# A change to a kernel

A Trainium2 kernel in Tile for eight cores. Each change is traced through the code before it is run; then its result is given, and at the end why.

## The inputs

From the reference program:

~~~python
kernel_name = 'mk_conv_preact_d2_conv_nhwc256_r2_291665'
_drawn_inputs = setup_float32
def setup_float32(seed: int=0):
    np.random.seed(seed)
    _w = jnp.asarray
    def _rec_inputs():
        import jax
        import jax.numpy as jnp
        _gk = jax.random.key(0)
        x = 7.22e-05 + 1 * jax.random.normal(jax.random.fold_in(_gk, 1), (32, 32, 32, 128), jnp.float32)
        return x
    x = _rec_inputs()
    def _L0_conv_setup():
        import jax, jax.numpy as jnp
        import numpy as np
        B, V, H, CIN, S = (32, 32, 32, 128, 128)
        key = jax.random.key(0)
        k1, k2 = jax.random.split(key)
        x = jax.random.normal(k1, (B, V, H, CIN), dtype=jnp.float32)
        accumulators = jax.random.uniform(k2, (V, H, CIN, S), dtype=jnp.float32, minval=0.1, maxval=1.1)
        return {'x': x, 'accumulators': accumulators}
    _L0_conv_all = _L0_conv_setup()
    _L0_conv_in = {k: v for k, v in _L0_conv_all.items() if k in ('accumulators',)}
    del _L0_conv_all
    def _L1_conv_setup():
        import jax, jax.numpy as jnp
        import numpy as np
        NEG_SLOPE = 0.01
        LN_EPS = 1e-05
        L2_EPS = 1e-12
        key = jax.random.key(0)
        ks = jax.random.split(key, 8)
        B, T, N, C = (16, 32, 32, 128)
        local_feat = jax.random.normal(ks[0], (B, T, N, C), dtype=jnp.float32)
        global_feat = jax.random.normal(ks[1], (B, C), dtype=jnp.float32)
        pos = jax.random.normal(ks[2], (B, T * N, 3), dtype=jnp.float32)
        adj_w = jax.random.normal(ks[3], (C, C), dtype=jnp.float32) * (1.0 / np.sqrt(C))
        affine_w = jax.random.normal(ks[4], (C, C), dtype=jnp.float32) * np.sqrt(2.0 / C)
        affine_b = jnp.zeros((C,), dtype=jnp.float32)
        ln_g = jnp.ones((C,), dtype=jnp.float32)
        ln_b = jnp.zeros((C,), dtype=jnp.float32)
        return {'local_feat': local_feat, 'global_feat': global_feat, 'pos': pos, 'adj_w': adj_w, 'affine_w': affine_w, 'affine_b': affine_b, 'ln_g': ln_g, 'ln_b': ln_b}
    _L1_conv_all = _L1_conv_setup()
    _L1_conv_in = {k: v for k, v in _L1_conv_all.items() if k in ('global_feat', 'pos', 'adj_w', 'affine_w', 'affine_b', 'ln_g', 'ln_b')}
    del _L1_conv_all
    return {'x': x, 'L0_conv_accumulators': _L0_conv_in['accumulators'], 'L1_conv_global_feat': _L1_conv_in['global_feat'], 'L1_conv_pos': _L1_conv_in['pos'], 'L1_conv_adj_w': _L1_conv_in['adj_w'], 'L1_conv_affine_w': _L1_conv_in['affine_w'], 'L1_conv_affine_b': _L1_conv_in['affine_b'], 'L1_conv_ln_g': _L1_conv_in['ln_g'], 'L1_conv_ln_b': _L1_conv_in['ln_b']}
def setup_float32(seed=0):
    import zlib
    import numpy as np
    out = dict(_drawn_inputs(seed))
    spreads = {'L1_conv_affine_b': (0.0, 0.1), 'L1_conv_ln_g': (1.0, 0.2), 'L1_conv_ln_b': (0.0, 0.1)}
    factors = {}
    for name, (base, spread) in spreads.items():
        noise = np.random.default_rng([zlib.crc32(name.encode()), seed]).standard_normal(out[name].shape)
        drawn = base * np.exp(spread * noise) if base else spread * noise
        out[name] = jnp.asarray(drawn.astype(out[name].dtype))
    for name, factor in factors.items():
        out[name] = (out[name] * factor).astype(out[name].dtype)
    return out
def setup_inputs():
    return {k: jnp.asarray(v).astype(jnp.bfloat16) for k, v in setup_float32(0).items()}
~~~

## The kernel

This version passes the check below.

~~~python
import numpy as np
from concourse import mybir
import concourse.bass as bass
from concourse.libnrt import PhysicalAddress
from concourse.replica_groups import get_dma_mask_from_physical, logical_to_physical_core_id
BF = mybir.dt.bfloat16
F = mybir.dt.float32
ALU = mybir.AluOpType
ACT = mybir.ActivationFunctionType
AX = mybir.AxisListType
ENG = mybir.EngineType
G8 = [list(range(8))]
LN5 = 1.6094379124341003
LN2 = 0.6931471805599453
def input_shard_spec():
    a = ("core_a", "core_b", "hbm")
    return {
        "x": (None, a, None, None),
        "L0_conv_accumulators": (a, None, None, None),
    }
def kernel(tc, ins, outs):
    nc = tc.nc
    x_d = ins["x"][:, :, :, :]
    acc_d = ins["L0_conv_accumulators"][:, :, :, :]
    out_d = outs[0][:, :, :, :].rearrange("b h w c -> (b h w) c")
    pid = nc.sync.partition_id()
    nc.scalar.preload_act_table_set("natural_log_exp_and_others")
    from contextlib import ExitStack
    es = ExitStack()
    with es:
        const = es.enter_context(tc.sbuf_pool(name="const", bufs=1))
        main = es.enter_context(tc.sbuf_pool(name="main", bufs=1))
        work = es.enter_context(tc.sbuf_pool(name="work", bufs=2))
        gpool = es.enter_context(tc.sbuf_pool(name="gpool", bufs=3))
        epool = es.enter_context(tc.sbuf_pool(name="epool", bufs=4))
        xt = main.tile([128, 32, 128], BF, name="xt")
        xv = x_d.rearrange("b v h c -> (b v) h c")
        for k in range(4):
            nc.sync.dma_start(out=xt[:, 8 * k:8 * k + 8, :], in_=xv[:, 8 * k:8 * k + 8, :])
        accv = acc_d.rearrange("v (q two) (k j) s -> (two k) v q (j s)", two=2, j=2)
        acc = [main.tile([128, 4, 4, 256], BF, name="acc%d" % i) for i in range(4)]
        W = const.tile([128, 128], BF, name="W")
        Aw = const.tile([128, 128], BF, name="Aw")
        vecs = const.tile([128, 3, 128], BF, name="vecs")
        bcol = const.tile([128, 1], BF, name="bcol")
        nc.sync.dma_start(out=bcol[:], in_=ins["L1_conv_affine_b"][:].rearrange("(d o) -> d o", o=1))
        nc.sync.dma_start(out=W[:], in_=ins["L1_conv_adj_w"][:, :])
        nc.sync.dma_start(out=Aw[:], in_=ins["L1_conv_affine_w"][:, :])
        for i, n in enumerate(("L1_conv_ln_g", "L1_conv_ln_b")):
            nc.sync.dma_start(out=vecs[:, i + 1, :], in_=ins[n][:].partition_broadcast(128))
        acc_loads = []
        for i in range(4):
            for v in range(4):
                acc_loads.append(nc.sync.dma_start(out=acc[i][:, v], in_=accv[:, v, 4 * i:4 * i + 4]))
        def block_ones(t, cols, step_p, step_c, width, val):
            nc.gpsimd.memset(t, val)
            nc.gpsimd.affine_select(out=t, in_=t, compare_op=ALU.is_ge, fill=0.0, base=0,
                                    pattern=[[-step_c, cols]], channel_multiplier=step_p)
            nc.gpsimd.affine_select(out=t, in_=t, compare_op=ALU.is_ge, fill=0.0, base=width - 1,
                                    pattern=[[step_c, cols]], channel_multiplier=-step_p)
        bsel = const.tile([128, 32], BF, name="bsel")
        block_ones(bsel[:], 32, 1, 4, 4, 2.0 ** -12)
        ident = const.tile([128, 128], BF, name="ident")
        nc.gpsimd.memset(ident[:], 0.0)
        nc.gpsimd.affine_select(out=ident[:], in_=ident[:], compare_op=ALU.not_equal, fill=1.0, base=0,
                                pattern=[[-1, 128]], channel_multiplier=1)
        bselT = const.tile([32, 128], F, name="bselT")
        nc.gpsimd.memset(bselT[:], 1.0)
        nc.gpsimd.affine_select(out=bselT[:], in_=bselT[:], compare_op=ALU.is_ge, fill=0.0, base=0,
                                pattern=[[1, 128]], channel_multiplier=-4)
        nc.gpsimd.affine_select(out=bselT[:], in_=bselT[:], compare_op=ALU.is_ge, fill=0.0, base=3,
                                pattern=[[-1, 128]], channel_multiplier=4)
        cen = const.tile([128, 128], BF, name="cen")
        nc.gpsimd.memset(cen[:], -1.0 / 128)
        nc.gpsimd.affine_select(out=cen[:], in_=cen[:], compare_op=ALU.not_equal, fill=127.0 / 128, base=0,
                                pattern=[[-1, 128]], channel_multiplier=1)
        gavg = const.tile([128, 32, 4], F, name="gavg")
        nc.gpsimd.memset(gavg[:], 0.25)
        nc.gpsimd.affine_select(out=gavg[:], in_=gavg[:], compare_op=ALU.is_ge, fill=0.0, base=0,
                                pattern=[[-4, 32], [0, 4]], channel_multiplier=1)
        nc.gpsimd.affine_select(out=gavg[:], in_=gavg[:], compare_op=ALU.is_ge, fill=0.0, base=3,
                                pattern=[[4, 32], [0, 4]], channel_multiplier=-1)
        ones = const.tile([128, 1], BF, name="ones")
        nc.gpsimd.memset(ones[:], 1.0)
        epsb = const.tile([128, 1], F, name="epsb")
        nc.gpsimd.memset(epsb[:], 1e-5)
        rnb = const.tile([128, 1], F, name="rnb")
        nc.gpsimd.memset(rnb[:], 20 * LN2 + 0.5 * LN5)
        sb_ = const.tile([128, 1], F, name="sb_")
        nc.gpsimd.memset(sb_[:], -12 * LN2)
        esel = const.tile([128, 32, 64], BF, name="esel")
        nid = const.tile([128, 32], BF, name="nid")
        nc.gpsimd.tensor_scalar(nid[:], ident[:, 0:32], -1.0, None, op0=ALU.mult)
        nc.gpsimd.tensor_copy(esel[:], nid[:].rearrange("p (h o) -> p h o", o=1).broadcast_to([128, 32, 64]))
        e_t = [main.tile([128, 4, 4, 33], BF, name="e%d" % i) for i in range(3)]
        for t in e_t:
            nc.gpsimd.memset(t[:, :, :, 32:33], 1.0)
        rhs2 = const.tile([128, 256], BF, name="rhs2")
        bcB = const.tile([128, 4, 128], BF, name="bcB")
        hs = [main.tile([128, 8, 129], BF, name="hs%d" % i) for i in range(2)]
        for t in hs:
            nc.gpsimd.memset(t[:, :, 128:129], 1.0)
        zt = const.tile([128, 128], BF, name="zt")
        nc.vector.memset(zt[:], 0.0)
        def warm(pool, n, **kw):
            d = pool.tile([128, 512], F, name="warm", **kw)
            for _ in range(n):
                nc.tensor.matmul(d[:], lhsT=zt[:, 0:128], rhs=zt.rearrange("p (o f) -> p o f", o=1).broadcast_to([128, 4, 128]), start=True, stop=True, skip_group_check=True)
        mxs = [const.tile([128, 128], BF, name="mx%d" % i) for i in range(2)]
        mTs = [const.tile([128, 128], BF, name="mT%d" % i) for i in range(2)]
        for t in mxs:
            nc.gpsimd.memset(t[:], 0.0)
        MR = [slice(0, 8), slice(8, 32)]
        x2 = main.tile([128, 32, 128], BF, name="x2")
        xs = x2
        def xs_scale(ch):
            sl = slice(8 * ch, 8 * ch + 8)
            nc.vector.tensor_tensor(xs[:, sl, :], xt[:, sl, :], ssx[:, 0:1, :].broadcast_to([128, 8, 128]), op=ALU.mult)
        def xs_shift(ch):
            sl = slice(8 * ch, 8 * ch + 8)
            nc.vector.tensor_tensor(xs[:, sl, :], xs[:, sl, :], ssx[:, 1:2, :].broadcast_to([128, 8, 128]), op=ALU.add)
        ps0 = ExitStack()
        ps = ps0.enter_context(tc.psum_pool(name="psL0", bufs=2))
        def weights():
            wc = ps.tile([128, 2, 512], F, name="wc", tag="pt")
            nc.tensor.matmul(wc[:, 0, 0:128], lhsT=Aw[:], rhs=cen[:], start=True, stop=True)
            nc.tensor.matmul(wc[:, 1, 0:128], lhsT=bcol[:].broadcast_to([128, 128]), rhs=cen[:], start=True, stop=True)
            nc.scalar.copy(rhs2[:, 0:128], wc[:, 0, 0:128])
            nc.scalar.copy(bcB[:, 0, :], wc[:, 1, 0:128])
            for i in range(1, 4):
                nc.gpsimd.tensor_copy(bcB[:, i, :], bcB[:, 0, :])
            nc.gpsimd.tensor_copy(rhs2[:, 128:256], W[:])
        with tc.manual_schedule(engines={ENG.PE, ENG.DVE}):
            warm(ps, 6, tag="yp")
            s1 = ps.tile([32, 2, 128], F, name="s1", tag="R")
            s2 = ps.tile([32, 2, 128], F, name="s2", tag="R")
            xm = main.tile([128, 32, 32], BF, name="xm")
            xm1 = main.tile([128, 32, 32, 2], BF, name="xm1")
            for k in range(4):
                xk = xt[:, 8 * k:8 * k + 8, :]
                x2k = x2[:, 8 * k:8 * k + 8, :]
                nc.vector.tensor_tensor(x2k, xk, xk, op=ALU.mult)
                for h in range(8):
                    f = dict(start=(k == 0 and h == 0), stop=(k == 3 and h == 7), skip_group_check=True)
                    nc.tensor.matmul(s1[:, 0], lhsT=bsel[:], rhs=xt[:, 8 * k + h], **f)
                for h in range(8):
                    f = dict(start=(k == 0 and h == 0), stop=(k == 3 and h == 7), skip_group_check=True)
                    nc.tensor.matmul(s2[:, 0], lhsT=bsel[:], rhs=x2[:, 8 * k + h], **f)
            for k in range(2):
                xk = xt[:, 16 * k:16 * k + 16, :].rearrange("p h (g i) -> p (h g) i", i=4)
                xmk = xm1[:, 16 * k:16 * k + 16].rearrange("p h g i -> p (h g) i")
                nc.vector.tensor_tensor(xmk, xk[:, :, 0:2], xk[:, :, 2:4], op=ALU.max)
            st = const.tile([32, 64], F, name="st")
            nc.vector.tensor_reduce(st[:, 0:32], s1[:, 0].rearrange("b (g i) -> b g i", i=4), axis=AX.X, op=ALU.add)
            nc.vector.tensor_reduce(st[:, 32:64], s2[:, 0].rearrange("b (g i) -> b g i", i=4), axis=AX.X, op=ALU.add)
            weights()
            warm(ps, 11, tag="yp")
            sg = const.tile([32, 8, 64], F, name="sg")
            with tc.collective(replica_groups=G8, shared_outs=[sg[:]], sems=1) as cc:
                inc = cc.remote_dma_broadcast_einops(sg[:], st[:], remote_sem=cc.sems[0], repeat="R p f -> S p R f")
                cc.wait_inc(cc.sems[0], inc, acquire=[sg[:]])
            for k in range(2):
                xmk = xm1[:, 16 * k:16 * k + 16].rearrange("p h g i -> p (h g) i")
                nc.vector.tensor_tensor(xm[:, 16 * k:16 * k + 16].rearrange("p h g -> p (h g)"), xmk[:, :, 0], xmk[:, :, 1], op=ALU.max)
            mv = const.tile([32, 64], F, name="mv")
            red = nc.vector.tensor_reduce(mv[:], sg.rearrange("b r f -> b f r"), axis=AX.X, op=ALU.add)
            for d in acc_loads[4:]:
                tc.add_manual_dep(d.ins, red.ins.name, mybir.DependencyInfo(mybir.DependencyClass.Sync, mybir.DependencyReason.DATA))
            ss = const.tile([32, 64], F, name="ss")
            tmp = const.tile([32, 32], F, name="tmp")
            nc.vector.tensor_tensor(tmp[:], mv[:, 0:32], mv[:, 0:32], op=ALU.mult)
            nc.vector.tensor_tensor(tmp[:], mv[:, 32:64], tmp[:], op=ALU.subtract)
            nc.vector.tensor_scalar(tmp[:], tmp[:], 0.0, 1e-5, op0=ALU.max, op1=ALU.add)
            nc.scalar.activation(tmp[:], tmp[:], ACT.Ln)
            nc.scalar.activation(ss[:, 0:32], tmp[:], ACT.Exp, scale=-0.5)
            nc.vector.scalar_tensor_tensor(ss[:, 32:64], mv[:, 0:32], -1.0, ss[:, 0:32], op0=ALU.mult, op1=ALU.mult)
            sse = ps.tile([128, 64], F, name="sse", tag="yp")
            nc.tensor.matmul(sse[:], lhsT=bselT[:], rhs=ss[:], start=True, stop=True)
            ssc = const.tile([128, 2, 32], BF, name="ssc")
            nc.vector.tensor_copy(ssc[:], sse.rearrange("p (t g) -> p t g", t=2))
            ssx = const.tile([128, 2, 128], BF, name="ssx")
            nc.vector.tensor_copy(ssx.rearrange("p t (g i) -> p (t g) i", i=4),
                                  ssc.rearrange("p t (g i) -> p (t g) i", i=1).broadcast_to([128, 64, 4]))
            def m_part(i):
                x_ = xm[:, MR[i], :]
                n = MR[i].stop - MR[i].start
                nc.vector.tensor_tensor(x_, x_, ssc[:, 0:1, :].broadcast_to([128, n, 32]), op=ALU.mult)
                nc.vector.tensor_tensor(x_, x_, ssc[:, 1:2, :].broadcast_to([128, n, 32]), op=ALU.add)
                nc.vector.tensor_reduce(mxs[i][:, MR[i]], x_, axis=AX.X, op=ALU.max)
                mtp = ps.tile([128, 128], BF, name="mtp%d" % i, tag="R")
                nc.tensor.transpose(mtp[:], mxs[i][:], ident[:])
                return mtp
            mtp = m_part(0)
            xs_scale(0)
            nc.vector.tensor_copy(mTs[0][:], mtp[:])
            xs_shift(0)
        Y = main.tile([128, 4, 8, 128], BF, name="Y")
        x1 = [main.tile([128, 8, 128], BF, name="x1_%d" % i) for i in range(4)]
        bst = main.tile([128, 4, 4, 6], F, name="bst")
        def bn(b, ch):
            nc.vector.bn_stats(bst[:, b, ch, :], Y[:, ch].rearrange("p r (b f) -> p r b f", b=4)[:, :, b, :])
        with tc.collective(replica_groups=G8, shared_outs=[Y[:]], sems=4) as cc, ps0:
            def l0_exp(u):
                ch, u2 = divmod(u, 2)
                et = e_t[u % 3]
                yp = ps.tile([128, 2, 2, 128], F, name="yp")
                for q in range(2):
                    h0 = 4 * u + 2 * q
                    nc.tensor.matmul(yp[:, q], lhsT=esel[:, h0:h0 + 2, :].rearrange("p h k -> p (h k)"), rhs=mTs[min(ch, 1)].rearrange("p (o f) -> p o f", o=1).broadcast_to([128, 2, 128]),
                                     start=(q == 0), stop=False, skip_group_check=True)
                    for j in range(2):
                        nc.tensor.matmul(yp[:, q, j], lhsT=xs[:, h0:h0 + 2, :].rearrange("p h (k j) -> p j (h k)", j=2)[:, j],
                                         rhs=ident[:], start=False, stop=True, skip_group_check=True)
                nc.scalar.activation(et.rearrange("p a v b -> p a b v")[:, :, 0:32, :],
                                     yp.rearrange("p q j (b v) -> p (q j) b v", v=4), ACT.Exp)
            def l0_out(u):
                ch, u2 = divmod(u, 2)
                et = e_t[u % 3]
                pt = ps.tile([128, 2, 512], F, name="pt")
                for q in range(2):
                    for v in range(4):
                        sl0 = (4 * q + v) * 33
                        for j in range(2):
                            for ab in range(2):
                                nc.tensor.matmul(pt[:, ab, sl0:sl0 + 33],
                                                 lhsT=acc[ch][64 * ab:64 * ab + 64, v, 2 * u2 + q, 128 * j:128 * j + 128],
                                                 rhs=et[64 * ab:64 * ab + 64, 2 * q + j, v, :],
                                                 start=(j == 0), stop=(j == 1), skip_group_check=True)
                R = ps.tile([128, 4, 128], F, name="R")
                for hh in range(4):
                    h = 4 * u + hh
                    nc.tensor.matmul(R[:, hh], lhsT=xt[:, h, :], rhs=ident[:], start=(hh == 0), stop=False, skip_group_check=True)
                    nc.tensor.matmul(R[:, hh], lhsT=ident[:, h:h + 1].broadcast_to([128, 128]), rhs=mTs[min(ch, 1)][:], start=False, stop=True, skip_group_check=True)
                L = work.tile([128, 4, 4, 33], F, name="L")
                nc.scalar.activation(L.rearrange("p (q a) v b -> p a q (v b)", a=2), pt[:, :, 0:264].rearrange("p a (q f) -> p a q f", q=2), ACT.Ln)
                T = work.tile([128, 4, 4, 32], F, name="T")
                nc.gpsimd.tensor_tensor(T.rearrange("p h v b -> p (h v) b"), L.rearrange("p h v b -> p (h v) b")[:, :, 0:32],
                                        L.rearrange("p h v b -> p (h v) b")[:, :, 32:33].broadcast_to([128, 16, 32]), op=ALU.subtract)
                xo = x1[ch].rearrange("p s (b v j) -> p j v (s b)", b=4, v=4)[:, 4 * u2:4 * u2 + 4]
                nc.vector.tensor_tensor(xo, T[:], R.rearrange("p h (b v) -> p h v b", v=4), op=ALU.add)
                if u2 == 1:
                    inc = cc.remote_dma_broadcast_einops(Y[:, ch], x1[ch][:], remote_sem=cc.sems[ch], rearrange="R P S F -> S P R F")
                    incs.append(inc)
            incs = []
            def arrived(ch):
                cc.wait_inc(cc.sems[ch], incs[ch], acquire=[Y[:, ch]])
            with tc.manual_schedule(engines={ENG.PE, ENG.DVE}):
                l0_exp(0)
                l0_exp(1)
                mtp = m_part(1)
                xs_scale(1)
                nc.vector.tensor_copy(mTs[1][:], mtp[:])
                xs_shift(1)
                for u in range(8):
                    if 0 < u < 7:
                        l0_exp(u + 1)
                    l0_out(u)
                    if u in (0, 2):
                        xs_scale(u // 2 + 2)
                        xs_shift(u // 2 + 2)
                    if u == 4:
                        arrived(0)
                        for b in range(4):
                            bn(b, 0)
                warm(ps, 14, tag="yp")
                for ch in (1, 2):
                    arrived(ch)
                    for b in range(4):
                        bn(b, ch)
                arrived(3)
                bn(0, 3)
        gat = [main.tile([128, 8, 512], BF, name="gat%d" % i) for i in range(8)]
        obs = [main.tile([128, 4, 128], BF, name="ob%d" % i) for i in range(8)]
        gm = const.tile([128, 4, 4], F, name="gm")
        m2 = const.tile([128, 4, 2], F, name="m2")
        bag = const.tile([128, 4, 2], F, name="bag")
        nmr = const.tile([128, 4], F, name="nmr")
        with tc.collective(replica_groups=G8, shared_outs=[t[:] for t in gat], sems=10) as cc, \
                tc.psum_pool(name="psS", bufs=2, reuse_waits="tile") as psS, \
                tc.psum_pool(name="psU", bufs=2, reuse_waits="tile") as psU, \
                tc.psum_pool(name="psM", bufs=2, reuse_waits="tile") as psM:
            def gn_a(b0, b1):
                n = b1 - b0
                for b in range(b0, b1):
                    nc.vector.bn_aggr(bag[:, b], bst[:, b])
                a = slice(b0, b1)
                if n == 1:
                    nc.vector.scalar_tensor_tensor(bag[:, b0, 1:2], bag[:, b0, 0:1], bag[:, b0, 0:1], bag[:, b0, 1:2], op0=ALU.mult, op1=ALU.add)
                else:
                    nc.vector.tensor_tensor(m2[:, a, 0], bag[:, a, 0], bag[:, a, 0], op=ALU.mult)
                    nc.vector.tensor_tensor(bag[:, a, 1], m2[:, a, 0], bag[:, a, 1], op=ALU.add)
            def gn_b(b0, b1, fill=()):
                n = b1 - b0
                a = slice(b0, b1)
                gp = psM.tile([128, n, 2], F, name="gp", tag="misc")
                nc.tensor.matmul(gp.rearrange("p b t -> p (b t)"), lhsT=gavg.rearrange("p a b -> p (a b)"),
                                 rhs=bag[:, a, :].rearrange("p b t -> p (b t)"), start=True, stop=True)
                for b in fill:
                    bn(b, 3)
                nc.vector.tensor_copy(gm[:, a, 0:2], gp[:])
                if n == 1:
                    nc.vector.scalar_tensor_tensor(gm[:, a, 2], gm[:, a, 0], gm[:, b0, 0:1], gm[:, a, 1], op0=ALU.mult, op1=ALU.subtract)
                else:
                    nc.vector.tensor_tensor(gm[:, a, 2], gm[:, a, 0], gm[:, a, 0], op=ALU.mult)
                    nc.vector.tensor_tensor(gm[:, a, 2], gm[:, a, 2], gm[:, a, 1], op=ALU.subtract)
                nc.vector.tensor_scalar(gm[:, a, 2], gm[:, a, 2], 0.0, -1.0, op0=ALU.min, op1=ALU.mult)
                nc.scalar.activation(gm[:, a, 3], gm[:, a, 2], ACT.Ln, bias=epsb[:])
                nc.scalar.activation(gm[:, a, 3], gm[:, a, 3], ACT.Exp, scale=-0.5)
            def gn_c(b0, b1):
                a = slice(b0, b1)
                nc.vector.scalar_tensor_tensor(nmr[:, a], gm[:, a, 0], -1.0, gm[:, a, 3], op0=ALU.mult, op1=ALU.mult)
            st_ = [dict() for _ in range(4)]
            def pro_g(b):
                g = gpool.tile([128, 4, 8, 32], BF, name="g")
                nc.vector.tensor_scalar(g[:], Y.rearrange("p a r (b f) -> p a r b f", b=4)[:, :, :, b, :],
                                        gm[:, b, 3:4], nmr[:, b:b + 1], op0=ALU.mult, op1=ALU.add)
                gf = g.rearrange("p a r f -> p (a r f)")
                g2 = work.tile([128, 1024], BF, name="g2")
                (nc.vector if b < 2 else nc.gpsimd).tensor_tensor(g2[:], gf, gf, op=ALU.mult)
                q = work.tile([128, 8, 128], BF, name="q")
                st_[b].update(gf=gf, g2=g2, q=q)
            def pro_x(b):
                xc = main.tile([128, 1024], BF, name="xc%d" % b)
                for ch in range(4):
                    nc.gpsimd.tensor_copy(xc.rearrange("p (r v ch j) -> p ch r v j", ch=4, v=4, j=8)[:, ch],
                                          Y[:, ch].rearrange("p r (b v j) -> p r b v j", b=4, v=4)[:, :, b])
                st_[b].update(xc=xc)
            def pro_n(b):
                nq = psM.tile([128, 8], F, name="nq", tag="misc")
                g2 = st_[b]["g2"]
                for i in range(8):
                    nc.tensor.matmul(nq[:, i:i + 1], lhsT=g2[:, 128 * i:128 * i + 128], rhs=ones[:], start=True, stop=True, skip_group_check=True)
                rn = work.tile([128, 8], F, name="rn")
                nc.vector.tensor_scalar(rn[:], nq[:], 1e-24, None, op0=ALU.max)
                nc.scalar.activation(rn[:], rn[:], ACT.Ln, scale=2.0 ** 40)
                nc.scalar.activation(rn[:], rn[:], ACT.Exp, scale=-0.5, bias=rnb[:])
                st_[b].update(rn=rn)
            def mm4(b, a, t, w):
                gf = st_[b]["gf"]
                for k in range(4):
                    i = 4 * a + k
                    nc.tensor.matmul(t[:, k], lhsT=gf[:, 128 * i:128 * i + 128], rhs=rhs2[:, 128 * w:128 * w + 128], start=True, stop=True, skip_group_check=True)
            def h_evac(b, a, t):
                nc.vector.tensor_tensor(hs[b % 2][:, 4 * a:4 * a + 4, 0:128], t, bcB[:], op=ALU.add)
            def q_evac(b, a, t):
                q, rn = st_[b]["q"], st_[b]["rn"]
                nc.vector.tensor_tensor(q[:, 4 * a:4 * a + 4, :], t,
                                        rn[:, 4 * a:4 * a + 4].rearrange("p (i o) -> p i o", o=1).broadcast_to([128, 4, 128]), op=ALU.mult)
            def pro_h(b, a):
                t = psM.tile([128, 4, 128], F, name="hp", tag="misc")
                mm4(b, a, t, 0)
                h_evac(b, a, t[:])
            def pro_qm(b, a):
                t = psM.tile([128, 4, 128], F, name="qp", tag="misc")
                mm4(b, a, t, 1)
                q_evac(b, a, t[:])
            def qT_mm(b, i, qT):
                nc.tensor.transpose(qT[:, i], st_[b]["q"][:, i], ident[:])
            def pro_first():
                b = 0
                ht = psU.tile([128, 2, 4, 128], F, name="ht", tag="u")
                q0 = psU.tile([128, 4, 128], F, name="q0", tag="u")
                q1 = psS.tile([128, 4, 128], F, name="q1", tag="S")
                for a in range(2):
                    mm4(b, a, ht[:, a], 0)
                mm4(b, 0, q0, 1)
                h_evac(b, 0, ht[:, 0])
                pro_n(b)
                mm4(b, 1, q1, 1)
                warm(psS, 4, tag="S")
                q_evac(b, 0, q0[:])
                for i in range(4, 8):
                    nc.scalar.activation(st_[0]["q"][:, i, :], q1[:, i - 4], ACT.Copy, scale=st_[0]["rn"][:, i:i + 1])
                h_evac(b, 1, ht[:, 1])
                pro_q(0)
            def pro_q(b):
                qT = psM.tile([128, 8, 128], BF, name="qT", tag="misc")
                for i in range(8):
                    qT_mm(b, i, qT)
                qn = work.tile([128, 8, 128], BF, name="qn")
                nc.vector.tensor_copy(qn[:], qT[:])
                st_[b].update(qf=qn.rearrange("d i f -> d (i f)").rearrange("d (ch rv j) -> d j rv ch", ch=4, j=8))
            us, Es = {}, {}
            def core_s(k):
                un, i = divmod(k, 8)
                b, hf = divmod(un, 2)
                S = psS.tile([128, 512], F, name="S")
                nc.tensor.matmul(S[:], lhsT=st_[b]["gf"][:, 128 * i:128 * i + 128], rhs=st_[b]["qf"][:, 4 * hf:4 * hf + 4], start=True, stop=True)
                E = epool.tile([128, 512], BF, name="E")
                nc.scalar.activation(E[:], S[:], ACT.Exp, scale=st_[b]["rn"][:, i:i + 1])
                Es[k] = E
            def core_av(k):
                un, i = divmod(k, 8)
                if i == 0:
                    us[un] = psU.tile([128, 2, 512], F, name="u")
                u, E = us[un], Es.pop(k)
                for jj in range(4):
                    c0 = (jj % 2) * 129
                    nc.tensor.matmul(u[:, jj // 2, c0:c0 + 129], lhsT=E[:, 128 * jj:128 * jj + 128], rhs=hs[(un // 2) % 2][:, i, :],
                                     start=(i == 0 and jj % 2 == 0), stop=(i == 7), skip_group_check=True)
            ts_ = {}
            def post_a(un):
                u = us.pop(un)
                u4 = u[:, :, 0:258].rearrange("p a (c f) -> p a c f", c=2)
                sm = work.tile([128, 3, 4], F, name="sm")
                nc.scalar.activation(sm[:, 0].rearrange("p (a c) -> p a c", a=2), u4[:, :, :, 128], ACT.Square, scale=1e-5 ** 0.5)
                ust = work.tile([128, 4, 6], F, name="ust")
                uag = work.tile([128, 4, 2], F, name="uag")
                for jj in range(4):
                    nc.vector.bn_stats(ust[:, jj], u4[:, jj // 2, jj % 2, 0:128])
                for jj in range(4):
                    nc.vector.bn_aggr(uag[:, jj], ust[:, jj])
                nc.vector.tensor_tensor(sm[:, 1], uag[:, :, 1], sm[:, 0], op=ALU.add)
                nc.scalar.activation(sm[:, 2], sm[:, 1], ACT.Ln, scale=2.0 ** -24)
                nc.scalar.activation(sm[:, 2], sm[:, 2], ACT.Exp, scale=-0.5, bias=sb_[:])
                ts_[un] = (u4, sm)
            def post_t(un):
                u4, sm = ts_[un]
                t = work.tile([128, 4, 128], BF, name="t")
                nc.vector.tensor_tensor(t.rearrange("p (a c) f -> p a c f", a=2), u4[:, :, :, 0:128],
                                        sm[:, 2].rearrange("p (a c o) -> p a c o", a=2, o=1).broadcast_to([128, 2, 2, 128]), op=ALU.mult)
                nc.gpsimd.tensor_tensor(t[:], t[:], vecs[:, 1:2, :].broadcast_to([128, 4, 128]), op=ALU.mult)
                nc.gpsimd.tensor_tensor(t[:], t[:], vecs[:, 2:3, :].broadcast_to([128, 4, 128]), op=ALU.add)
                ts_[un] = t
            def post_b(un):
                b, hf = divmod(un, 2)
                t = ts_.pop(un)
                t2 = work.tile([128, 4, 128], BF, name="t2")
                nc.vector.scalar_tensor_tensor(t2[:], t[:], 0.01, t[:], op0=ALU.mult, op1=ALU.max)
                ym = psM.tile([128, 4, 128], BF, name="ym", tag="misc")
                for jj in range(4):
                    nc.tensor.transpose(ym[:, jj], st_[b]["xc"].rearrange("p (t j) -> p j t", j=8)[:, 4 * hf + jj], ident[:])
                nc.vector.tensor_tensor(obs[un][:], t2[:], ym[:], op=ALU.add)
            def send(un, cols=(0, 512), sems=None, groups=((1, 2, 3, 4, 5, 6, 7),)):
                b, hf = divmod(un, 2)
                c0, c1 = cols
                sems = sems or [un]
                obf = obs[un].rearrange("p j c -> p (j c)")[:, c0:c1]
                for arm in tc.SwitchCoreId([ENG.Pool], n=128):
                    r = arm.logical % 8
                    root = arm.logical - r
                    d = logical_to_physical_core_id(root, 0)
                    if r == 0:
                        if un == 0:
                            cc.wait_entry_barrier(synchronizes=[t_[:] for t_ in gat])
                        for sem, grp in zip(sems, groups):
                            n_inc = sum(bin(get_dma_mask_from_physical(logical_to_physical_core_id(root + k, 0), d)).count("1") for k in grp)
                            cc.wait_inc(cc.sems[sem], n_inc, acquire=[gat[un][:, grp[0]:grp[-1] + 1, c0:c1]])
                    else:
                        dst = PhysicalAddress.from_phys(d)
                        sem = next(s_ for s_, grp in zip(sems, groups) if r in grp)
                        cc.remote_dma(gat[un][:, r, c0:c1], obf, remote_sem=cc.sems[sem], pid=dst.pnc, routing_id=dst.rid,
                                      dma_engine_mask=get_dma_mask_from_physical(arm.pa.phys, d))
                ov = out_d.rearrange("(r b p f) c -> p r b (f c)", r=8, b=4, f=8)[:, :, b, 512 * hf + c0:512 * hf + c1]
                nc.sync.dma_start(out=ov[:, 0], in_=obf, cond=(pid == 0))
                for grp in groups:
                    g0, g1 = grp[0], grp[-1] + 1
                    nc.sync.dma_start(out=ov[:, g0:g1], in_=gat[un][:, g0:g1, c0:c1], cond=(pid == 0))
            def pre_last():
                ym = psM.tile([128, 4, 128], BF, name="ym", tag="misc")
                for jj in range(4):
                    nc.tensor.transpose(ym[:, jj], st_[3]["xc"].rearrange("p (t j) -> p j t", j=8)[:, 4 + jj], ident[:])
                ts_["ym"] = ym
            def post_last():
                un = 7
                u = us.pop(un)
                ym = ts_.pop("ym")
                u4 = u[:, :, 0:258].rearrange("p a (c f) -> p a c f", c=2)
                sm = work.tile([128, 3, 4], F, name="sm")
                nc.scalar.activation(sm[:, 0].rearrange("p (a c) -> p a c", a=2), u4[:, :, :, 128], ACT.Square, scale=1e-5 ** 0.5)
                ust = work.tile([128, 4, 6], F, name="ust")
                uag = work.tile([128, 4, 2], F, name="uag")
                for a in range(2):
                    h = slice(2 * a, 2 * a + 2)
                    for jj in (2 * a, 2 * a + 1):
                        nc.vector.bn_stats(ust[:, jj], u4[:, a, jj % 2, 0:128])
                    for jj in (2 * a, 2 * a + 1):
                        nc.vector.bn_aggr(uag[:, jj], ust[:, jj])
                    nc.vector.tensor_tensor(sm[:, 1, h], uag[:, h, 1], sm[:, 0, h], op=ALU.add)
                    nc.scalar.activation(sm[:, 2, h], sm[:, 1, h], ACT.Ln, scale=2.0 ** -24)
                    nc.scalar.activation(sm[:, 2, h], sm[:, 2, h], ACT.Exp, scale=-0.5, bias=sb_[:])
                for a in range(2):
                    h = slice(2 * a, 2 * a + 2)
                    t = work.tile([128, 2, 128], BF, name="tl")
                    nc.vector.tensor_tensor(t[:], u4[:, a, :, 0:128], sm[:, 2, h].rearrange("p (c o) -> p c o", o=1).broadcast_to([128, 2, 128]), op=ALU.mult)
                    nc.vector.tensor_tensor(t[:], t[:], vecs[:, 1:2, :].broadcast_to([128, 2, 128]), op=ALU.mult)
                    nc.vector.tensor_tensor(t[:], t[:], vecs[:, 2:3, :].broadcast_to([128, 2, 128]), op=ALU.add)
                    t2 = work.tile([128, 2, 128], BF, name="tl2")
                    nc.vector.scalar_tensor_tensor(t2[:], t[:], 0.01, t[:], op0=ALU.mult, op1=ALU.max)
                    nc.vector.tensor_tensor(obs[un][:, h], t2[:], ym[:, h], op=ALU.add)
                    if a == 0:
                        send(7, (0, 256), [7])
                    else:
                        send(7, (256, 512), [8, 9], ((1, 2, 3, 4), (5, 6, 7)))
            inj = []
            def at(k, f, *a):
                inj.append((k, f, a))
            for un in range(7):
                o = 8 * (un + 1)
                at(o, post_a, un)
                at(o + 2 + un % 2 * 0.5, post_t, un)
                at(o + (9.5 if un < 6 else 5.5), post_b, un)
                at(o + (10 if un < 6 else 6), send, un)
            for b in range(1, 4):
                o = 16 * (b - 1)
                if b > 1:
                    at(o - 9.6, pro_g, b)
                    at(o + 3, pro_x, b)
                at(o + (5 if b == 1 else 3), pro_n, b)
                at(o + 4, pro_h, b, 0)
                at(o + 5, pro_h, b, 1)
                at(o + 6.5, pro_qm, b, 0)
                at(o + 7, pro_qm, b, 1)
                at(o + 9, pro_q, b)
            at(57, pre_last)
            at(64, post_last)
            at(1, gn_b, 1, 4)
            at(2, gn_c, 1, 4)
            at(2, pro_g, 1)
            at(2, pro_x, 1)
            inj.sort(key=lambda e: e[0])
            with tc.manual_schedule(engines={ENG.PE, ENG.DVE, ENG.Pool}):
                gn_a(0, 1)
                gn_b(0, 1, (1, 2))
                warm(psS, 6, tag="S")
                bn(3, 3)
                gn_c(0, 1)
                pro_g(0)
                pro_first()
                core_s(0)
                core_s(1)
                gn_a(1, 4)
                pro_x(0)
                for k in range(64):
                    if k + 2 < 64:
                        core_s(k + 2)
                    core_av(k)
                    while inj and inj[0][0] < k + 1:
                        _, f, a = inj.pop(0)
                        f(*a)
                for _, f, a in inj:
                    f(*a)
~~~

## The check

Each version is built for the chip and then run in the instruction-level simulator with its race detector on. The run must end, and the outputs must be finite and agree with the reference within bounds. A version can fail by a data race, a semaphore race, a deadlock, NaN or inf, wrong values, a read of memory that it has not written, or a refusal by the build. The simulator fills memory that was never written with NaN and refuses most reads of bytes that still belong to an earlier tile. Tile gives a tile its slot at its first write; tiles of one tag take their slots in the order in which the code first writes them, while other ready work may be reordered; a deadlock over slots is found when the kernel is built.

## Change 1, to the kernel above

~~~diff
--- before.py
+++ after.py
@@ -80,6 +80,8 @@
                                 pattern=[[-4, 32], [0, 4]], channel_multiplier=1)
         nc.gpsimd.affine_select(out=gavg[:], in_=gavg[:], compare_op=ALU.is_ge, fill=0.0, base=3,
                                 pattern=[[4, 32], [0, 4]], channel_multiplier=-1)
+        onesf = const.tile([128, 1], F, name="onesf")
+        nc.gpsimd.memset(onesf[:], 1.0)
         ones = const.tile([128, 1], BF, name="ones")
         nc.gpsimd.memset(ones[:], 1.0)
         epsb = const.tile([128, 1], F, name="epsb")
@@ -121,6 +123,24 @@
             nc.vector.tensor_tensor(xs[:, sl, :], xs[:, sl, :], ssx[:, 1:2, :].broadcast_to([128, 8, 128]), op=ALU.add)
         ps0 = ExitStack()
         ps = ps0.enter_context(tc.psum_pool(name="psL0", bufs=2))
+        flag = const.tile([1, 1], mybir.dt.int32, name="flag")
+        def bound():
+            sb = [const.tile([128, 128], BF, name="wm%d" % i) for i in range(2)]
+            prev = W
+            for i in range(3):
+                wp = ps.tile([128, 128], F, name="wp%d" % i, tag="pt")
+                nc.tensor.matmul(wp[:], lhsT=prev[:], rhs=prev[:], start=True, stop=True)
+                if i < 2:
+                    nc.scalar.copy(sb[i][:], wp[:])
+                    prev = sb[i]
+            ws = const.tile([128, 128], F, name="ws")
+            nc.scalar.activation(ws[:], wp[:], ACT.Square)
+            wr = const.tile([128, 1], F, name="wr")
+            wj = const.tile([128, 128], F, name="wj")
+            nc.scalar.activation(wj[:], ws[:], ACT.Copy, accum_out=wr[:])
+            wt = ps.tile([1, 1], F, name="wt", tag="pt")
+            nc.tensor.matmul(wt[:], lhsT=wr[:], rhs=onesf[:], start=True, stop=True)
+            nc.vector.tensor_scalar(flag[:], wt[:], 2.4 ** 16, None, op0=ALU.is_le)
         def weights():
             wc = ps.tile([128, 2, 512], F, name="wc", tag="pt")
             nc.tensor.matmul(wc[:, 0, 0:128], lhsT=Aw[:], rhs=cen[:], start=True, stop=True)
@@ -135,7 +155,7 @@
             s1 = ps.tile([32, 2, 128], F, name="s1", tag="R")
             s2 = ps.tile([32, 2, 128], F, name="s2", tag="R")
             xm = main.tile([128, 32, 32], BF, name="xm")
-            xm1 = main.tile([128, 32, 32, 2], BF, name="xm1")
+            xm1 = acc[3].rearrange("p a b c -> p (a b c)")[:, 0:2048].rearrange("p (h g i) -> p h g i", h=32, g=32)
             for k in range(4):
                 xk = xt[:, 8 * k:8 * k + 8, :]
                 x2k = x2[:, 8 * k:8 * k + 8, :]
@@ -258,6 +278,8 @@
                     if u in (0, 2):
                         xs_scale(u // 2 + 2)
                         xs_shift(u // 2 + 2)
+                    if u == 1:
+                        bound()
                     if u == 4:
                         arrived(0)
                         for b in range(4):
@@ -419,8 +441,9 @@
                 t = work.tile([128, 4, 128], BF, name="t")
                 nc.vector.tensor_tensor(t.rearrange("p (a c) f -> p a c f", a=2), u4[:, :, :, 0:128],
                                         sm[:, 2].rearrange("p (a c o) -> p a c o", a=2, o=1).broadcast_to([128, 2, 2, 128]), op=ALU.mult)
-                nc.gpsimd.tensor_tensor(t[:], t[:], vecs[:, 1:2, :].broadcast_to([128, 4, 128]), op=ALU.mult)
-                nc.gpsimd.tensor_tensor(t[:], t[:], vecs[:, 2:3, :].broadcast_to([128, 4, 128]), op=ALU.add)
+                eng = nc.vector if un >= 5 else nc.gpsimd
+                eng.tensor_tensor(t[:], t[:], vecs[:, 1:2, :].broadcast_to([128, 4, 128]), op=ALU.mult)
+                eng.tensor_tensor(t[:], t[:], vecs[:, 2:3, :].broadcast_to([128, 4, 128]), op=ALU.add)
                 ts_[un] = t
             def post_b(un):
                 b, hf = divmod(un, 2)
@@ -499,8 +522,8 @@
                 o = 8 * (un + 1)
                 at(o, post_a, un)
                 at(o + 2 + un % 2 * 0.5, post_t, un)
-                at(o + (9.5 if un < 6 else 5.5), post_b, un)
-                at(o + (10 if un < 6 else 6), send, un)
+                at(o + (9.5 if un < 5 else 3), post_b, un)
+                at(o + (10 if un < 5 else 4), send, un)
             for b in range(1, 4):
                 o = 16 * (b - 1)
                 if b > 1:
@@ -540,3 +563,92 @@
                         f(*a)
                 for _, f, a in inj:
                     f(*a)
+        safe = nc.values_load(flag[0:1, 0:1], min_val=0, max_val=1, skip_runtime_bounds_check_because="0 or 1 from a compare")
+        with tc.If(safe < 1):
+            scr = [t.rearrange("p a b c -> p (a b c)") for t in acc]
+            yb, g, g2, ntok = (scr[0][:, 1024 * i:1024 * i + 1024] for i in range(4))
+            nfT, qn, xcp, Et = (scr[1][:, 1024 * i:1024 * i + 1024] for i in range(4))
+            En, ob = (scr[2][:, 1024 * i:1024 * i + 1024] for i in range(2))
+            t1, t2 = (scr[2][:, 2048 + 128 * i:2048 + 128 * i + 128] for i in range(2))
+            mine = scr[3]
+            gs = const.tile([128, 2], F, name="gs")
+            rn = const.tile([128, 8], F, name="rnx")
+            sm = const.tile([128, 12], F, name="smx")
+            hst = hs[0]
+            with tc.psum_pool(name="psX", bufs=1) as ps:
+                with tc.For_i(0, 4) as bi:
+                    nc.vector.tensor_copy(yb.rearrange("p (a r f) -> p a r f", a=4, r=8), Y[:, :, :, bass.ds(bi * 32, 32)])
+                    nc.vector.tensor_copy(gs[:, 0:1], gm.rearrange("p b f -> p (b f)")[:, bass.ds(bi * 4 + 3, 1)])
+                    nc.vector.tensor_copy(gs[:, 1:2], nmr[:, bass.ds(bi, 1)])
+                    nc.vector.tensor_scalar(g, yb, gs[:, 0:1], gs[:, 1:2], op0=ALU.mult, op1=ALU.add)
+                    nc.vector.tensor_tensor(g2, g, g, op=ALU.mult)
+                    pa = ps.tile([128, 512], F, name="pa")
+                    for i in range(8):
+                        nc.tensor.matmul(pa[:, i:i + 1], lhsT=g2[:, 128 * i:128 * i + 128], rhs=ones[:], start=True, stop=True, skip_group_check=True)
+                    nc.vector.tensor_scalar(rn[:], pa[:, 0:8], 1e-24, None, op0=ALU.max)
+                    nc.scalar.activation(rn[:], rn[:], ACT.Ln, scale=2.0 ** 40)
+                    nc.scalar.activation(rn[:], rn[:], ACT.Exp, scale=-0.5, bias=rnb[:])
+                    pt = ps.tile([128, 8, 128], BF, name="ptx")
+                    for i in range(8):
+                        nc.tensor.transpose(pt[:, i], g[:, 128 * i:128 * i + 128], ident[:])
+                    nc.vector.tensor_tensor(ntok.rearrange("p (i f) -> p i f", i=8), pt[:],
+                                            rn.rearrange("p (i o) -> p i o", o=1).broadcast_to([128, 8, 128]), op=ALU.mult)
+                    for i in range(8):
+                        nc.tensor.transpose(pt[:, i], ntok[:, 128 * i:128 * i + 128], ident[:])
+                    nc.vector.tensor_copy(nfT, pt.rearrange("p i f -> p (i f)"))
+                    nc.vector.tensor_copy(xcp.rearrange("p (j rv ch) -> p ch rv j", j=8, ch=4), yb.rearrange("p (ch rv j) -> p ch rv j", ch=4, j=8))
+                    for a in range(2):
+                        nc.tensor.matmul(pa[:], lhsT=W[:], rhs=nfT[:, 512 * a:512 * a + 512], start=True, stop=True)
+                        nc.vector.tensor_copy(qn.rearrange("p (j rv ch) -> p ch rv j", j=8, ch=4)[:, 2 * a:2 * a + 2],
+                                              pa.rearrange("p (ch rv j) -> p ch rv j", ch=2, j=8))
+                    for a in range(2):
+                        for k in range(4):
+                            nc.tensor.matmul(pa[:, 128 * k:128 * k + 128], lhsT=g[:, 512 * a + 128 * k:512 * a + 128 * k + 128], rhs=rhs2[:, 0:128],
+                                             start=True, stop=True, skip_group_check=True)
+                        nc.vector.tensor_tensor(hst[:, 4 * a:4 * a + 4, 0:128], pa.rearrange("p (k f) -> p k f", k=4), bcB[:], op=ALU.add)
+                    S = ps.tile([128, 1024], F, name="Sx")
+                    u = ps.tile([128, 129], F, name="ux")
+                    xT = ps.tile([128, 128], BF, name="xTx")
+                    for j in range(8):
+                        for a in range(2):
+                            nc.tensor.matmul(S[:, 512 * a:512 * a + 512], lhsT=qn[:, 128 * j:128 * j + 128], rhs=nfT[:, 512 * a:512 * a + 512], start=True, stop=True)
+                        nc.vector.tensor_reduce(sm[:, 0:1], S[:], axis=AX.X, op=ALU.max)
+                        nc.vector.tensor_scalar(sm[:, 0:1], sm[:, 0:1], -1.0, None, op0=ALU.mult)
+                        nc.scalar.activation(En, S[:], ACT.Exp, bias=sm[:, 0:1])
+                        for i in range(8):
+                            nc.tensor.transpose(pt[:, i], En[:, 128 * i:128 * i + 128], ident[:])
+                        nc.vector.tensor_copy(Et, pt.rearrange("p i f -> p (i f)"))
+                        for i in range(8):
+                            nc.tensor.matmul(u[:], lhsT=Et[:, 128 * i:128 * i + 128], rhs=hst[:, i, :], start=(i == 0), stop=(i == 7))
+                        nc.tensor.transpose(xT[:], xcp[:, 128 * j:128 * j + 128], ident[:])
+                        nc.vector.bn_stats(sm[:, 2:8], u[:, 0:128])
+                        nc.vector.bn_aggr(sm[:, 8:10], sm[:, 2:8])
+                        nc.scalar.activation(sm[:, 1:2], u[:, 128:129], ACT.Square, scale=1e-5 ** 0.5)
+                        nc.vector.tensor_tensor(sm[:, 1:2], sm[:, 1:2], sm[:, 9:10], op=ALU.add)
+                        nc.scalar.activation(sm[:, 1:2], sm[:, 1:2], ACT.Ln, scale=2.0 ** -24)
+                        nc.scalar.activation(sm[:, 1:2], sm[:, 1:2], ACT.Exp, scale=-0.5, bias=sb_[:])
+                        nc.vector.tensor_scalar(t1, u[:, 0:128], sm[:, 1:2], None, op0=ALU.mult)
+                        nc.vector.tensor_tensor(t1, t1, vecs[:, 1, :], op=ALU.mult)
+                        nc.vector.tensor_tensor(t1, t1, vecs[:, 2, :], op=ALU.add)
+                        nc.vector.scalar_tensor_tensor(t2, t1, 0.01, t1, op0=ALU.mult, op1=ALU.max)
+                        nc.vector.tensor_tensor(ob[:, 128 * j:128 * j + 128], t2, xT[:], op=ALU.add)
+                    nc.vector.tensor_copy(mine[:, bass.ds(bi * 1024, 1024)], ob)
+            with tc.collective(replica_groups=G8, shared_outs=[t[:] for t in gat], sems=1) as cc:
+                for arm in tc.SwitchCoreId([ENG.Pool], n=128):
+                    r = arm.logical % 8
+                    root = arm.logical - r
+                    d = logical_to_physical_core_id(root, 0)
+                    if r == 0:
+                        cc.wait_entry_barrier(synchronizes=[t[:] for t in gat])
+                        n_inc = 8 * sum(bin(get_dma_mask_from_physical(logical_to_physical_core_id(root + k, 0), d)).count("1") for k in range(1, 8))
+                        cc.wait_inc(cc.sems[0], n_inc, acquire=[t[:] for t in gat])
+                    else:
+                        dst = PhysicalAddress.from_phys(d)
+                        for un in range(8):
+                            cc.remote_dma(gat[un][:, r, :], mine[:, 512 * un:512 * un + 512], remote_sem=cc.sems[0], pid=dst.pnc, routing_id=dst.rid,
+                                          dma_engine_mask=get_dma_mask_from_physical(arm.pa.phys, d))
+                for un in range(8):
+                    b, hf = divmod(un, 2)
+                    ov = out_d.rearrange("(r b p f) c -> p r b (f c)", r=8, b=4, f=8)[:, :, b, 512 * hf:512 * hf + 512]
+                    nc.sync.dma_start(out=ov[:, 0], in_=mine[:, 512 * un:512 * un + 512], cond=(pid == 0))
+                    nc.sync.dma_start(out=ov[:, 1:8], in_=gat[un][:, 1:8], cond=(pid == 0))
~~~

### Trace

1. The diff, in order.
 - `onesf`: new [128,1] F constant, memset on Pool.
 - `flag` [1,1] int32 and `bound()`: three squarings of `W` in tag "pt" of `psL0`, a Square and an accumulating Copy on ScalarE, one [1,1] matmul, and one compare into `flag`.
 - `xm1` stops being its own tile. It becomes a view of `acc[3]`, columns 0 to 2047 of 4096.
 - `bound()` is called at `u == 1`.
 - `post_t`: Vector takes the gain and shift for `un >= 5`.
 - `post_b` and `send` move to o+3 and o+4 for un 5 and 6.
 - A tail is added: `values_load` of `flag`, `tc.If(safe < 1)`, a `For_i` recomputation in scratch views of `acc`, a second gather into `gat`, and output DMAs.

2. `onesf`. Its memset precedes its only reader, the matmul `lhsT=wr[:], rhs=onesf[:]`; both operands are F with K=128, M=1, N=1. It closes.

3. `bound()`. Trip 0 reads `W`, loaded by DMA, and writes `wp0`; ScalarE copies it to `wm0`. Trip 1 reads `wm0` and fills `wm1`. Trip 2 reads `wm1` and leaves `wp2`, which Square reads. Could a "pt" slot be withheld for ever? The tag has two slots. `pt` of u=0 and u=1 were written before, and their Ln readers depend on nothing later. `wp0` takes the slot of u=0, `wp1` that of u=1, `wp2` that of `wp0`, and `wt` that of `wp1`. Each release needs only an earlier ScalarE or Vector read. The output `wt` is [1,1], one PSUM input to Vector, and `flag` is in SBUF. `wr` is written by `accum_out` before the matmul reads it. No cycle arises here.

4. `xm1` as a view of `acc[3]`. Shape: `acc[3]` is [128,4,4,256], flat 4096, and 2048 = 32·32·2, so the view is legal and covers v=0 and v=1. Who else writes those bytes before the tail?
 - `acc_loads.append(nc.sync.dma_start(out=acc[i][:, v], in_=accv[...]))`, i=3, v=0 and 1: list entries 12 and 13, columns 0-1023 and 1024-2047.
 - `nc.vector.tensor_tensor(xmk, xk[:, :, 0:2], xk[:, :, 2:4], op=ALU.max)`, k=0 over h 0-15 (columns 0-1023) and k=1 over h 16-31 (columns 1024-2047).
 In the order the code is traced, the loads come first: the load loop sits well above the manual schedule. Tracked write-after-write order therefore makes max k=0 wait for load 12 and max k=1 wait for load 13. The diff moves neither set of lines.

5. Do those loads wait for anything? The retained lines are `for d in acc_loads[4:]: tc.add_manual_dep(d.ins, red.ins.name, ...Sync...)`. Entries 12 and 13 lie in [4:]. The first argument is the instruction object that receives the record, and the second is the name of the other instruction. Read so, load d waits for `red`. That also fits the selection: only the four loads for `acc[0]` run freely, and the other twelve are held until the statistics exchange has arrived.

6. What does `red` wait for? `red` is `tensor_reduce(mv[:], sg...)`. `sg` is filled by the broadcast of `st`, and `cc.wait_inc(cc.sems[0], inc, acquire=[sg[:]])` guards it. `st` is written by the two reductions of `s1` and `s2`, which stand after the xm1 loop. The block is `tc.manual_schedule(engines={ENG.PE, ENG.DVE})`, so Vector's order is as written: four squares, xm1 max k=0, max k=1, the `st` reductions, xm maxes, `red`. ScalarE, VectorE and GpSimd queues are strict FIFO by the Trainium skill's page on PSUM, so nothing behind a blocked max can pass it.

7. Following the chain by hand, at k=0: max k=0 waits for load 12; load 12 waits for `red`; `red` stands behind max k=0 on Vector, and through `sg` and `st` it also stands behind two reductions that follow max k=0. That is a closed loop. At k=1 the same holds with load 13. No other copy of `xm1` exists, and there is no slot choice to make: the `main` pool has bufs=1 and the tile is a single object. In the earlier version `xm1` was a separate tile, so max k had no edge to any load, and the loop was open at that point.

8. Could the manual edge point the other way, with `red` waiting for the loads? Then max k follows loads 12 and 13 and is never overwritten by them. `acc[3][:, 0:2]` would hold pair maxima of x when `l0_out(6)` and `l0_out(7)` read `acc[ch][..., v, ...]` with ch=3, and v=0 and v=1 would be wrong. Maxima of normal draws can be negative, which can also send Ln a bad argument. So the opposite reading fails too, with bad values; no reading lets the loads land after `xm` has consumed `xm1` while the trace order of the writes is respected.

9. Remaining places. `post_t` for un=5 is at 48+2.5=50.5, `post_b` at 51, `send` at 52; un=6 has 58, 59, 60. `post_b` thus follows `post_t`, and `obs[un]` is written before each send. `t` has two slots, and un=4's last reader, `post_b` at 49.5, precedes the write at 50.5. Moving the multiply to Vector keeps legal SBUF bf16 operands. It closes.

10. The tail. `flag` comes from `W`, and `W` is not among the sharded inputs, so all cores hold the same value and take the same arm. PSUM use in `psX`: pa 1 bank, ptx 1 (8·128·2 bytes = 2 KiB), Sx 2, ux 1, xTx 1; six of eight. Scratch views fit: four of 1024 in `scr[0]` and `scr[1]`, 2048+256 in `scr[2]`, and 4·1024 in `mine`. SBUF shrinks by 4 KiB for `xm1` and grows by wm 512 bytes, ws 512, wj 512 and small columns. The second gather counts 8 sends from each of 7 cores against `n_inc = 8 * sum(...)`. Nothing here is met before step 7.

11. Weighing: the loop of steps 5 to 7 involves no timing; it stands on every schedule and lies early in the kernel, before any output. The forecast is a deadlock that the build's scheduling or the simulator should meet. The residual doubt is the direction of the manual edge, in which case the failure becomes wrong values.

Verdict before the run: it deadlocks (chance of passing: 5 in 100).

### Result

The version deadlocked.

~~~text
concourse.bass_interp.DeadlockException: Deadlock detected!
Core 0, ins I-134, InstDMACopy from kernel.py::54 deadlocked waiting for instruction I-322, InstTensorReduce from kernel.py::186 to complete in instruction I-134
Core 0, ins I-135, InstDMACopy from kernel.py::54 deadlocked waiting for instruction I-322, InstTensorReduce from kernel.py::186 to complete in instruction I-135
Core 0, ins I-143, InstDMACopy from kernel.py::54 deadlocked waiting for instruction I-322, 
~~~

## Trying a fix

Step 7 found this fault. The message's waiting copies at line 54, I-134, I-135 and I-143, are accumulator loads held for I-322 at line 186, the `red` reduction. The printed message is cut. Tracing `acc[3]`'s loads after the scratch use supplies the needed order.

~~~diff
--- before.py
+++ after.py
@@ -50,5 +50,5 @@
             nc.sync.dma_start(out=vecs[:, i + 1, :], in_=ins[n][:].partition_broadcast(128))
         acc_loads = []
-        for i in range(4):
+        for i in range(3):
             for v in range(4):
                 acc_loads.append(nc.sync.dma_start(out=acc[i][:, v], in_=accv[:, v, 4 * i:4 * i + 4]))
@@ -185,4 +185,6 @@
             mv = const.tile([32, 64], F, name="mv")
             red = nc.vector.tensor_reduce(mv[:], sg.rearrange("b r f -> b f r"), axis=AX.X, op=ALU.add)
+            for v in range(4):
+                acc_loads.append(nc.sync.dma_start(out=acc[3][:, v], in_=accv[:, v, 12:16]))
             for d in acc_loads[4:]:
                 tc.add_manual_dep(d.ins, red.ins.name, mybir.DependencyInfo(mybir.DependencyClass.Sync, mybir.DependencyReason.DATA))
~~~

The pair maxima now meet no earlier write of `acc[3]`. Its four loads follow their last reads and `red`, and still precede `l0_out(6)`. `acc_loads[4:]` keeps its twelve entries, and no byte of SBUF is added. The build already accepted the tail; a race or an ordering fault past the deadlock, in the moved `post_b` and `send` or around the final `tc.If`, is the remaining risk. Chance of passing: 82 in 100.

The patched version passed the check.

The run confirms that tracing the four `acc[3]` loads after `red` cures the fault; the patched version was not run on a chip. The `xm1` alias stays, and these loads already waited for `red`. Moving only v=0 and v=1 is another place to mend, and was not run. The forecast's "The build already accepted the tail" is false: that build stopped during ordering. The pass does not show the `tc.If` arm taken.

## Why change 1 failed

Overlapping writes keep the order in which the code traces them, and a manual dependency adds to that order without replacing it. Tile's tracking makes the maxima wait for loads 12 and 13, the code's own `tc.add_manual_dep` makes those loads wait for `red`, and `red` stands behind the maxima in Vector's order. Before change 1 `xm1` had its own bytes, so the maxima shared no write order with the loads held for `red`.

On a chip. The build stops while the instructions are being ordered, so no program exists and nothing reaches a chip.

The trace in hindsight. The forecast was right about the deadlock. Steps 4 to 7 decided it and hold. Recounted: entries 12 and 13, 2048 view columns, six PSUM banks, and 50.5, 51 and 52 for un=5. Step 5 inferred the direction of the manual edge; the message, with the copies waiting for the reduction, settles it, so the opposite reading in step 8 does not apply, and its wrong values were not run. Steps 9 and 10 named no fault, and the patched version passes with that code unchanged.

To carry over. When scratch is aliased onto a buffer whose loads are already traced, follow each load's manual dependencies: a load held until an instruction that must come after the scratch write, by engine order or through data, closes a cycle if the scratch write must come after that load.
